# Rebalancing the Q/K three-way bf16 split between Pool and Vector, and retiming the FFN down-projection and next-half projection places

A Trainium2 kernel in raw Bass, reviewed for correctness before it was run.

## The reference

~~~python
import numpy as np
import jax
import jax.numpy as jnp
def _softmax(x, axis=-1):
    return jax.nn.softmax(x, axis=axis)
def _gelu(x):
    return jax.nn.gelu(x, approximate=True)
def _silu(x):
    return jax.nn.silu(x)
def _sigmoid(x):
    return jax.nn.sigmoid(x)
def _layernorm(x, axis=-1, eps=1e-05):
    m = jnp.mean(x, axis=axis, keepdims=True)
    v = jnp.var(x, axis=axis, keepdims=True)
    return (x - m) / jnp.sqrt(v + eps)
def _scatter_add(tgt, idx, src, axis=0):
    return tgt.at[idx].add(src)
def _segment_sum(src, seg, n):
    return jax.ops.segment_sum(src, seg, n)
kernel_name = 'mk_seq_preln_d1_jaxref_r8_a9734f'
def setup_inputs(seed: int=0):
    np.random.seed(seed)
    _w = jnp.asarray
    def _L0_attn_setup():
        import jax, jax.numpy as jnp
        import numpy as np
        D_MODEL = 128
        N_HEAD = 16
        HEAD_DIM = D_MODEL // N_HEAD
        D_INNER = 512
        N_LAYER = 4
        NEG = jnp.finfo(jnp.float32).min
        def _ln(x, w, b):
            m = x.mean(-1, keepdims=True)
            v = ((x - m) ** 2).mean(-1, keepdims=True)
            return (x - m) * jax.lax.rsqrt(v + 1e-06) * w + b
        def _pos_emb(k_len):
            pos = jnp.arange(k_len - 1, -1, -1, dtype=jnp.float32)
            inv = 1.0 / 10000.0 ** (jnp.arange(0, HEAD_DIM, 2, dtype=jnp.float32) / HEAD_DIM)
            s = pos[:, None] * inv[None, :]
            return jnp.concatenate([jnp.sin(s), jnp.cos(s)], axis=-1)
        def _rel_shift(x, q_len, k_len):
            B, H = (x.shape[0], x.shape[1])
            zp = jnp.zeros((B, H, q_len, 1), x.dtype)
            xp = jnp.concatenate([zp, x], axis=-1).reshape(B, H, k_len + 1, q_len)
            return xp[:, :, 1:, :].reshape(B, H, q_len, k_len)
        def _attn(xn, Wq, bq, Wk, bk, Wv, bv, Wo, bo, u):
            B, S, _ = xn.shape
            sh = lambda t: t.reshape(B, S, N_HEAD, HEAD_DIM).transpose(0, 2, 1, 3)
            q = sh(xn @ Wq.T + bq)
            k = sh(xn @ Wk.T + bk)
            v = sh(xn @ Wv.T + bv)
            scores = jnp.einsum('bhqd,bhkd->bhqk', q, k)
            r = _pos_emb(S)
            rel = jnp.einsum('bhqd,ld->bhql', q + u[None, :, None, :], r)
            scores = (scores + _rel_shift(rel, S, S)) * HEAD_DIM ** (-0.5)
            mask = jnp.arange(S)[None, :] > jnp.arange(S)[:, None]
            scores = jnp.where(mask[None, None], NEG, scores)
            p = jax.nn.softmax(scores, axis=-1)
            ctx = jnp.einsum('bhqk,bhkd->bhqd', p, v).transpose(0, 2, 1, 3).reshape(B, S, D_MODEL)
            return ctx @ Wo.T + bo
        key = jax.random.key(seed)
        ks = jax.random.split(key, 20)
        B, S = (4, 128)
        p = lambda k, shp, s=0.02: jax.random.normal(k, shp, dtype=jnp.float32) * s
        L = N_LAYER
        return {'x': jax.random.normal(ks[0], (B, S, D_MODEL), dtype=jnp.float32), 'Wq': p(ks[1], (L, D_MODEL, D_MODEL)), 'bq': jnp.zeros((L, D_MODEL)), 'Wk': p(ks[2], (L, D_MODEL, D_MODEL)), 'bk': jnp.zeros((L, D_MODEL)), 'Wv': p(ks[3], (L, D_MODEL, D_MODEL)), 'bv': jnp.zeros((L, D_MODEL)), 'Wo': p(ks[4], (L, D_MODEL, D_MODEL)), 'bo': jnp.zeros((L, D_MODEL)), 'u_bias': p(ks[5], (L, N_HEAD, HEAD_DIM), 0.02), 'W1': p(ks[6], (L, D_INNER, D_MODEL)), 'b1': jnp.zeros((L, D_INNER)), 'W2': p(ks[7], (L, D_MODEL, D_INNER)), 'b2': jnp.zeros((L, D_MODEL)), 'ln1_w': jnp.ones((L, D_MODEL)), 'ln1_b': jnp.zeros((L, D_MODEL)), 'ln2_w': jnp.ones((L, D_MODEL)), 'ln2_b': jnp.zeros((L, D_MODEL))}
    _L0_attn_in = _L0_attn_setup()
    def _L0_ffn_setup():
        import jax, jax.numpy as jnp
        import numpy as np
        import math
        D_MODEL, D_FF, N_EXPERTS, TOP_K, N_SHARED = (128, 512, 8, 2, 1)
        B, T = (4, 128)
        SCALE = 1.0 / math.sqrt(N_SHARED + TOP_K / N_EXPERTS)
        key = jax.random.key(seed)
        ks = jax.random.split(key, 10)
        s1 = 1.0 / math.sqrt(D_MODEL)
        s2 = 1.0 / math.sqrt(D_FF)
        return {'x': jax.random.normal(ks[0], (B, T, D_MODEL), dtype=jnp.float32), 'w_router': jax.random.normal(ks[1], (N_EXPERTS, D_MODEL), dtype=jnp.float32) * s1, 'W1': jax.random.normal(ks[2], (N_EXPERTS, D_FF, D_MODEL), dtype=jnp.float32) * s1, 'b1': jax.random.normal(ks[3], (N_EXPERTS, D_FF), dtype=jnp.float32) * 0.02, 'W2': jax.random.normal(ks[4], (N_EXPERTS, D_MODEL, D_FF), dtype=jnp.float32) * s2, 'b2': jax.random.normal(ks[5], (N_EXPERTS, D_MODEL), dtype=jnp.float32) * 0.02, 'Ws1': jax.random.normal(ks[6], (D_FF, D_MODEL), dtype=jnp.float32) * s1, 'bs1': jax.random.normal(ks[7], (D_FF,), dtype=jnp.float32) * 0.02, 'Ws2': jax.random.normal(ks[8], (D_MODEL, D_FF), dtype=jnp.float32) * s2, 'bs2': jax.random.normal(ks[9], (D_MODEL,), dtype=jnp.float32) * 0.02}
    _L0_ffn_in = _L0_ffn_setup()
    _d = {'L0_attn_x': _L0_attn_in['x'], 'L0_attn_Wq': _L0_attn_in['Wq'], 'L0_attn_bq': _L0_attn_in['bq'], 'L0_attn_Wk': _L0_attn_in['Wk'], 'L0_attn_bk': _L0_attn_in['bk'], 'L0_attn_Wv': _L0_attn_in['Wv'], 'L0_attn_bv': _L0_attn_in['bv'], 'L0_attn_Wo': _L0_attn_in['Wo'], 'L0_attn_bo': _L0_attn_in['bo'], 'L0_attn_u_bias': _L0_attn_in['u_bias'], 'L0_attn_W1': _L0_attn_in['W1'], 'L0_attn_b1': _L0_attn_in['b1'], 'L0_attn_W2': _L0_attn_in['W2'], 'L0_attn_b2': _L0_attn_in['b2'], 'L0_attn_ln1_w': _L0_attn_in['ln1_w'], 'L0_attn_ln1_b': _L0_attn_in['ln1_b'], 'L0_attn_ln2_w': _L0_attn_in['ln2_w'], 'L0_attn_ln2_b': _L0_attn_in['ln2_b'], 'L0_ffn_w_router': _L0_ffn_in['w_router'], 'L0_ffn_W1': _L0_ffn_in['W1'], 'L0_ffn_b1': _L0_ffn_in['b1'], 'L0_ffn_W2': _L0_ffn_in['W2'], 'L0_ffn_b2': _L0_ffn_in['b2'], 'L0_ffn_Ws1': _L0_ffn_in['Ws1'], 'L0_ffn_bs1': _L0_ffn_in['bs1'], 'L0_ffn_Ws2': _L0_ffn_in['Ws2'], 'L0_ffn_bs2': _L0_ffn_in['bs2']}
    _x0 = _d['L0_attn_x']
    _d['L0_attn_x'] = jax.random.normal(jax.random.fold_in(jax.random.key(seed), 1), (2, 1024, 128), dtype=_x0.dtype)
    del _x0
    return _d
def reference(L0_attn_x, L0_attn_Wq, L0_attn_bq, L0_attn_Wk, L0_attn_bk, L0_attn_Wv, L0_attn_bv, L0_attn_Wo, L0_attn_bo, L0_attn_u_bias, L0_attn_W1, L0_attn_b1, L0_attn_W2, L0_attn_b2, L0_attn_ln1_w, L0_attn_ln1_b, L0_attn_ln2_w, L0_attn_ln2_b, L0_ffn_w_router, L0_ffn_W1, L0_ffn_b1, L0_ffn_W2, L0_ffn_b2, L0_ffn_Ws1, L0_ffn_bs1, L0_ffn_Ws2, L0_ffn_bs2):
    def _L0_attn_ref(x, Wq, bq, Wk, bk, Wv, bv, Wo, bo, u_bias, W1, b1, W2, b2, ln1_w, ln1_b, ln2_w, ln2_b):
        import jax, jax.numpy as jnp
        import numpy as np
        D_MODEL = 128
        N_HEAD = 16
        HEAD_DIM = D_MODEL // N_HEAD
        D_INNER = 512
        N_LAYER = 4
        NEG = jnp.finfo(jnp.float32).min
        def _ln(x, w, b):
            m = x.mean(-1, keepdims=True)
            v = ((x - m) ** 2).mean(-1, keepdims=True)
            return (x - m) * jax.lax.rsqrt(v + 1e-06) * w + b
        def _pos_emb(k_len):
            pos = jnp.arange(k_len - 1, -1, -1, dtype=jnp.float32)
            inv = 1.0 / 10000.0 ** (jnp.arange(0, HEAD_DIM, 2, dtype=jnp.float32) / HEAD_DIM)
            s = pos[:, None] * inv[None, :]
            return jnp.concatenate([jnp.sin(s), jnp.cos(s)], axis=-1)
        def _rel_shift(x, q_len, k_len):
            B, H = (x.shape[0], x.shape[1])
            zp = jnp.zeros((B, H, q_len, 1), x.dtype)
            xp = jnp.concatenate([zp, x], axis=-1).reshape(B, H, k_len + 1, q_len)
            return xp[:, :, 1:, :].reshape(B, H, q_len, k_len)
        def _attn(xn, Wq, bq, Wk, bk, Wv, bv, Wo, bo, u):
            B, S, _ = xn.shape
            sh = lambda t: t.reshape(B, S, N_HEAD, HEAD_DIM).transpose(0, 2, 1, 3)
            q = sh(xn @ Wq.T + bq)
            k = sh(xn @ Wk.T + bk)
            v = sh(xn @ Wv.T + bv)
            scores = jnp.einsum('bhqd,bhkd->bhqk', q, k)
            r = _pos_emb(S)
            rel = jnp.einsum('bhqd,ld->bhql', q + u[None, :, None, :], r)
            scores = (scores + _rel_shift(rel, S, S)) * HEAD_DIM ** (-0.5)
            mask = jnp.arange(S)[None, :] > jnp.arange(S)[:, None]
            scores = jnp.where(mask[None, None], NEG, scores)
            p = jax.nn.softmax(scores, axis=-1)
            ctx = jnp.einsum('bhqk,bhkd->bhqd', p, v).transpose(0, 2, 1, 3).reshape(B, S, D_MODEL)
            return ctx @ Wo.T + bo
        h = x
        for l in range(N_LAYER):
            xn = _ln(h, ln1_w[l], ln1_b[l])
            a = _attn(xn, Wq[l], bq[l], Wk[l], bk[l], Wv[l], bv[l], Wo[l], bo[l], u_bias[l])
            h = h + a
            fn = _ln(h, ln2_w[l], ln2_b[l])
            ff = jax.nn.gelu(fn @ W1[l].T + b1[l], approximate=False) @ W2[l].T + b2[l]
            h = h + ff
        return h
    def _L0_ffn_ref(x, w_router, W1, b1, W2, b2, Ws1, bs1, Ws2, bs2):
        import jax, jax.numpy as jnp
        import numpy as np
        import math
        D_MODEL, D_FF, N_EXPERTS, TOP_K, N_SHARED = (128, 512, 8, 2, 1)
        B, T = (4, 128)
        SCALE = 1.0 / math.sqrt(N_SHARED + TOP_K / N_EXPERTS)
        logits = jnp.einsum('btd,ed->bte', x, w_router)
        probs = jax.nn.softmax(logits, axis=-1)
        vals, idx = jax.lax.top_k(probs, TOP_K)
        gates = jnp.sum(jax.nn.one_hot(idx, N_EXPERTS, dtype=x.dtype) * vals[..., None], axis=-2)
        hs = jax.nn.gelu(jnp.einsum('btd,fd->btf', x, Ws1) + bs1)
        acc = jnp.einsum('btf,df->btd', hs, Ws2) + bs2
        h = jax.nn.gelu(jnp.einsum('btd,efd->btef', x, W1) + b1)
        y = jnp.einsum('btef,edf->bted', h, W2) + b2
        acc = acc + jnp.einsum('bted,bte->btd', y, gates)
        return SCALE * acc
    x = L0_attn_x
    x = x + _L0_attn_ref(_layernorm(x, axis=-1), L0_attn_Wq, L0_attn_bq, L0_attn_Wk, L0_attn_bk, L0_attn_Wv, L0_attn_bv, L0_attn_Wo, L0_attn_bo, L0_attn_u_bias, L0_attn_W1, L0_attn_b1, L0_attn_W2, L0_attn_b2, L0_attn_ln1_w, L0_attn_ln1_b, L0_attn_ln2_w, L0_attn_ln2_b)
    x = x + _L0_ffn_ref(_layernorm(x, axis=-1), L0_ffn_w_router, L0_ffn_W1, L0_ffn_b1, L0_ffn_W2, L0_ffn_b2, L0_ffn_Ws1, L0_ffn_bs1, L0_ffn_Ws2, L0_ffn_bs2)
    return x
_drawn_inputs = setup_inputs
def setup_inputs(seed=0):
    import zlib
    import numpy as np
    out = dict(_drawn_inputs(seed))
    spreads = {'L0_attn_bq': (0.0, 0.8),
     'L0_attn_bk': (0.0, 2.0),
     'L0_attn_bv': (0.0, 0.331),
     'L0_attn_bo': (0.0, 0.1),
     'L0_attn_b1': (0.0, 0.303),
     'L0_attn_b2': (0.0, 0.1),
     'L0_attn_ln1_w': (1.0, 0.6),
     'L0_attn_ln1_b': (0.0, 0.8),
     'L0_attn_ln2_w': (1.0, 0.6),
     'L0_attn_ln2_b': (0.0, 0.8)}
    factors = {'L0_attn_Wq': 8.0,
     'L0_attn_Wk': 8.0,
     'L0_attn_Wv': 4.356,
     'L0_attn_u_bias': 34.1,
     'L0_ffn_b1': 22.301,
     'L0_ffn_b2': 8.0,
     'L0_ffn_bs1': 8.0,
     'L0_ffn_bs2': 5.965}
    for name, (base, spread) in spreads.items():
        noise = np.random.default_rng([zlib.crc32(name.encode()), seed]).standard_normal(out[name].shape)
        drawn = base * np.exp(spread * noise) if base else spread * noise
        out[name] = jnp.asarray(drawn.astype(out[name].dtype))
    for name, factor in factors.items():
        out[name] = (out[name] * factor).astype(out[name].dtype)
    return out
~~~

## The kernel before

This version passed the check below.

Parts that the change does not touch are left out, as marked.

~~~python
import concourse.bass as bass
from concourse import mybir
from contextlib import ExitStack
import numpy as np
F32 = mybir.dt.float32
BF16 = mybir.dt.bfloat16
I32 = mybir.dt.int32
ALU = mybir.AluOpType
ACT = mybir.ActivationFunctionType
AX = mybir.AxisListType
B, S, D = 2, 1024, 128
L, NH, DH = 4, 16, 8
FF, E = 512, 8
P = 128
QT = S // P
BLK = 512
NB = S // BLK
TB = BLK // P
G = 4
NQ = NH // G
FT = FF // P
NT = B * QT
EXPERTS = E + 1
SCALE = float(DH) ** -0.5
MOE_SCALE = 1.0 / float(np.sqrt(1 + 2 / E))
NEG = -3.0e38
EPS_OUT, EPS_LAYER = 1e-5, 1e-6
Q_PARTS = (0, 0, 0, 1, 1, 2)
K_PARTS = (0, 1, 2, 0, 1, 0)
Q_RUNS = ((0, 3, 0), (1, 2, 0), (2, 1, 0))
K_RUNS = ((0, 3, 1), (0, 2, 1), (0, 1, 1))
NP = len(Q_PARTS)
REL = NP * DH
SHIFT = 2 * REL
ROWS = SHIFT + 2
UNITS = [(0, 0), (0, 3), (0, 1), (0, 2), (1, 0), (1, 5), (1, 1), (1, 7), (1, 2), (1, 6), (1, 3), (1, 4)]
CHUNKS = [(1, 0, 256), (3, 0, 512), (4, 0, 512), (5, 0, 512), (0, 0, 128), (2, 0, 384), (5, 512, 256),
          (6, 0, 512), (6, 512, 384), (7, 0, 512), (4, 512, 128), (7, 512, 512)]
NU = len(UNITS)
AHEAD = NU + 3
FIRST_OF = [0, 4]
LAST_OF = [3, NU - 1]
WHOLE = 256
LAG = 2
RING = 4
V_COLS = DH + 1
A_USES, A_ACT, A_DVE = 10, 8, 2
A_POOL, A_SPLIT = 7, 6
D_USES, D_ACT, D_DVE = 16, 12, 4
NEWTON = 3
LN_OPS = 2 * QT + 2 + 4 * NEWTON
VA, VD = 8, 8
D_ROW = (4, 6)
D_CONTEXT, D_WO = (8, 9), (10, 11)
D_STATS, D_AGGR, D_NEWTON, D_CENTRE = (12, 13), 14, 15, (18, 19)
D_ROW2 = (19, 20)
D_TURN = (19, 20)
D_UP, D_GELU, D_DOWN = (21, 25), 29, (31, 35)
A_STATS, A_AGGR, A_NEWTON, A_CENTRE = (39, 40), 41, 42, (45, 46)
A_BLOCK = (47, 52)
A_HIGH, A_MIDDLE = (2, 4, 4), (5, 6, 7)
A_ADDS = (3, 4, 5, 5, 6, 7, 8)
PLACES = A_BLOCK[1] + A_ADDS[-1] + 1
ORDER = np.arange(P).reshape(NQ, G, DH).transpose(0, 2, 1).reshape(P)
def diagonal(u):
    b, t = UNITS[u]
    return t >= TB * b
def span(u):
    b, t = UNITS[u]
    first = max(0, t - TB * b) * P
    return first, BLK - first
MASKED = [u for u in range(NU) if diagonal(u)]
def build(nc, x_d, wa_d, va_d, wd_d, vd_d, rows_d, wr_d, we_d, be_d, ident_d, identb_d, maskb_d, rot_d, kst_d,
          out_d):
    ctx = ExitStack()
    with ctx:
        def sb(name, shape, dt=F32):
            return ctx.enter_context(nc.sbuf_tensor(name, shape, dt))
        def sem(name):
            return ctx.enter_context(nc.semaphore(name))
        scratch = nc.dram_tensor("split_scratch", [B, 3, 3, D, S], BF16, kind="Internal").ap()
# ... lines 82 to 89 left out
        rot = sb("rot", [P, 2, S])
        split = sb("split", [P, NB, 3, 3, BLK], BF16)
        work = sb("work", [P, NB, 4, BLK])
        wa = sb("wa", [P, 4, D])
        va = sb("va", [P, VA])
# ... lines 95 to 128 left out
        gates_e = sb("gates_e", [P, EXPERTS, NT])
        flat = work[:, :, :, :].rearrange("p a b c -> p (a b c)")
        x2_t = flat[:, 0:NT * P]
        gates_t = flat[0:EXPERTS, NT * P:2 * NT * P]
        def bank(name):
            return ctx.enter_context(nc.psum_tensor(name, [P, 512], F32))
# ... lines 135 to 148 left out
        exp_done = sem("exp_done")
        mask_done = sem("mask_done")
        pv_done = sem("pv_done")
        pv_read = sem("pv_read")
        max_ready = sem("max_ready")
        max_done = sem("max_done")
        merged = sem("merged")
        small_ready = sem("small_ready")
        small_read = sem("small_read")
        neg_done = sem("neg_done")
        rden_done = sem("rden_done")
        bias_sum = sem("bias_sum")
        a_ready, a_act, a_dve_n = sem("a_ready"), sem("a_act"), sem("a_turned2")
        a_turned = sem("a_turned")
        a_split = [sem(f"a_split{n}") for n in range(NB)]
        a_pool = [sem(f"a_pool{n}") for n in range(NB)]
        a_normed, d_normed = sem("a_normed"), sem("d_normed")
        d_ready, d_act, d_dve = sem("d_ready"), sem("d_act"), sem("d_dve")
        d_gelu = sem("d_gelu")
        bias_added = sem("bias_added")
        ln_a, ln_d, ln_x = sem("ln_a"), sem("ln_d"), sem("ln_x")
        x_normed = sem("x_normed")
        xt_ready, xt_read = sem("xt_ready"), sem("xt_read")
        router_done, router = sem("router_done"), sem("router")
        router_exp = sem("router_exp")
        gates_ready, gates_read = sem("gates_ready"), sem("gates_read")
        b2_ready, b2_read = sem("b2_ready"), sem("b2_read")
        we_in = [sem("we_in0"), sem("we_in1")]
        up_ready, gelu_done = sem("up_ready"), sem("gelu_done")
        down_ready, acc_done = sem("down_ready"), sem("acc_done")
        gate_copied = sem("gate_copied")
# ... lines 180 to 196 left out
        def load_stacks(sp, H, s):
            b = H[1]
            ch = slice(s * G * DH, (s + 1) * G * DH)
            for what, dst, row, runs in ((0, q_stack, 0, Q_RUNS), (1, q_stack, REL, Q_RUNS),
                                         (2, k_stack, 0, K_RUNS)):
                for first, count, step in runs:
                    parts = scratch[b, first:first + (count if step else 1), what, ch, :]\
                        .rearrange("i (d g) t -> i d (g t)", g=G)
                    n = count * DH
                    sp.dma_start(dst[row:row + n, s, :, :].rearrange("p g t -> p (g t)"),
                                 parts.broadcast_to((count, DH, G * S))).then_inc(stack_in[s], 16)
                    row += n
        N_STACK = 16 * 3 * len(Q_RUNS)
        def load_shift(sp, q, s, par):
            sp.wait_ge(neg_done, q * 2 + 2)
            for i in range(2):
                sp.dma_start(q_stack[SHIFT + i:SHIFT + i + 1, s, :, :].rearrange("o g (t c) -> o (g t) c", c=P),
                             neg_top[:, par, i, :]).then_inc(shift_in[s], 16)
        def store_split(sp, H):
            if not isinstance(H[0], int) or H[0] > 0:
                for s in range(NQ):
                    sp.wait_ge(stack_in[s], (H[0] - 1) * N_STACK + 16)
            for n in range(NB):
                for what, ready in ((0, 0), (1, 2), (2, 1)):
                    sp.wait_ge(a_pool[n], H[0] * A_POOL + 5 + ready + 1)
                    sp.dma_start(scratch[H[1], :, what, :, n * BLK:(n + 1) * BLK].rearrange("a c t -> c a t"),
                                 split[:, n, :, what, :]).then_inc(split_out, 16)
            sp.wait_ge(split_out, (H[0] + 1) * (16 * 3 * NB) + 16)
        def load_a_weights(sp, l):
            if isinstance(l, int):
                w, v = wa_d[l], va_d[l]
            else:
                w = wa_d[bass.ds(l, 1)].rearrange("o p n -> (o p) n")
                v = va_d[bass.ds(l, 1)].rearrange("o p n -> (o p) n")
            sp.dma_start(wa[:, :, :].rearrange("p a n -> p (a n)"), w).then_inc(wa_in, 16)
            sp.dma_start(va[:, 0:VA - 1], v).then_inc(wa_in, 16)
        def load_d_weights(sp, l):
            if isinstance(l, int):
                w, v, r = wd_d[l], vd_d[l], rows_d[l:l + 1]
            else:
                w = wd_d[bass.ds(l, 1)].rearrange("o p n -> (o p) n")
                v = vd_d[bass.ds(l, 1)].rearrange("o p n -> (o p) n")
# ... lines 239 to 245 left out
        N_WA, N_WD = 32, 80
        def sp_half(sp, H, b, layer, before=True, more=True):
            nxt = (H + 1, 1 - b)
            if more and b == 1:
                for done, count in ((a_act, A_ACT), (a_dve_n, A_DVE), (a_ready, A_USES)):
                    sp.wait_ge(done, (H + 1) * count)
                    sp.sem_inc(passed, 1)
# ... lines 253 to 268 left out
            if before and b == 0:
# ... lines 270 to 272 left out
                load_d_weights(sp, layer)
        def statistics(dve, chain, base, src, t0, n, eps, stages=(0, 1, 2, 3)):
            for half in range(2):
                if half in stages:
                    for t in range(half * n // 2, (half + 1) * n // 2):
                        nc.vector.bn_stats(stats[:, t, :], src[:, t0 + t, :]).then_inc(chain, 1)
            if 2 in stages:
                dve.wait_ge(chain, base + n)
# ... lines 281 to 286 left out
        def first_root(dve, chain, base, n, eps):
            dve.wait_ge(chain, base + 2 * n)
            nc.vector.tensor_scalar(var[:, 0:n], moments[:, 0:n, 1], float(eps), None, ALU.add).then_inc(chain, 1)
            dve.wait_ge(chain, base + 2 * n + 1)
            nc.vector.tensor_scalar(rstd[:, 0:n].bitcast(I32), var[:, 0:n].bitcast(I32), -0.5, float(0x5f3759df),
                                    ALU.mult, ALU.add).then_inc(chain, 1)
        def newton_steps(eng, ops, chain, base, n):
            v, r, w = var[:, 0:n], rstd[:, 0:n], newton[:, 0:n]
            for i in range(NEWTON):
# ... lines 296 to 301 left out
                eng.sem_inc(passed, 1)
                ops.tensor_scalar(w, w, -0.5, 1.5, ALU.mult, ALU.add).then_inc(chain, 1)
                eng.wait_ge(chain, k + 3)
                ops.tensor_tensor(r, r, w, ALU.mult).then_inc(chain, 1)
        def centre(dst, src, t, ts):
            return nc.vector.tensor_scalar(dst[:, t, :], src[:, ts, :], moments[:, t, 0:1], rstd[:, t:t + 1],
                                           ALU.subtract, ALU.mult)
        def norm_steps(dve, p, H, b, chain, places, normed):
            stat, aggr, newt, cent = places
# ... lines 311 to 322 left out
        def a_dve(dve, p, H, b, layer):
            norm_steps(dve, p, H, b, ln_a, (A_STATS, A_AGGR, A_NEWTON, A_CENTRE), a_normed)
            if p == A_NEWTON:
                dve.wait_ge(wa_in, (layer + 1) * N_WA)
                nc.vector.tensor_tensor(va[:, 7:8], va[:, 3:4], va[:, 4:5], ALU.add).then_inc(bias_sum, 1)
                dve.wait_ge(bias_sum, H + 1)
                for n in range(NB):
                    dve.wait_ge(a_pool[n], H * A_POOL + 1)
            for n in range(NB):
                tok = slice(n * BLK, (n + 1) * BLK)
                if p == A_BLOCK[n] + 2:
                    dve.wait_ge(a_act, H * A_ACT + 4 * n + 2)
                    nc.vector.scalar_tensor_tensor(work[:, n, 2, :], work[:, n, 0, :], va[:, 2:3], rot[:, 0, tok],
                                                   ALU.add, ALU.mult).then_inc(a_turned, 1)
                    dve.wait_ge(a_ready, H * A_USES + 5 * n + 3)
                    nc.vector.scalar_tensor_tensor(work[:, n, 3, :], bank_proj[:, :], va[:, 7:8],
                                                   rot[:, 1, tok], ALU.add, ALU.mult).then_inc(a_dve_n, 1)
        def a_pe(pe, p, H, b, layer, first=False):
            for n in range(NB):
                j = p - A_BLOCK[n]
                if not 0 <= j < 5:
                    continue
                if j == 3:
                    pe.wait_ge(a_dve_n, H * A_DVE + n + 1)
                elif j > 0 or n > 0:
                    pe.wait_ge(a_act, H * A_ACT + 4 * n + (0, 1, 2, 0, 3)[j])
                elif not first:
                    pe.wait_ge(d_dve, (H - 1) * D_DVE)
                if j == 0:
                    pe.wait_ge(a_normed, H * NB + n + 1)
                    for t in range(TB):
                        last = nc.tensor.transpose(bank_proj[:, t * P:(t + 1) * P], centred[:, n * TB + t, :],
                                                   ident[:, :])
                elif j < 4:
                    if j == 1 and n == 0:
                        pe.wait_ge(wa_in, (layer + 1) * N_WA)
                    last = nc.tensor.matmul(bank_proj[:, :], wa[:, j - 1, :], xn_t[:, n * BLK:(n + 1) * BLK],
                                            start=True, stop=True)
                else:
                    for t in range(TB):
                        tt = n * TB + t
# ... lines 364 to 366 left out
        PARTS = ((0, 0), (2, 1), (1, 2))
        def a_act_steps(act, p, H, b, layer):
            for n in range(NB):
                j = p - A_BLOCK[n]
                pool = H * A_POOL + 1
                if 0 <= j < 5 and j != 2:
                    if n == 0 and j == 0:
                        act.wait_ge(wa_in, (layer + 1) * N_WA)
                    if j == 0:
                        act.wait_ge(a_pool[n], pool)
                    act.wait_ge(a_ready, H * A_USES + 5 * n + j + 1)
                    if j == 0:
                        nc.scalar.activation(xn_t[:, n * BLK:(n + 1) * BLK], bank_proj[:, :], ACT.Identity,
                                             bias=va[:, 6:7], scale=va[:, 5:6]).then_inc(a_act, 1)
                    elif j == 4:
                        nc.scalar.activation(values[:, b, n * TB:(n + 1) * TB, :, 0:DH],
                                             bank_proj[:, :].rearrange("p (t h d) -> p t h d", t=TB, d=DH),
                                             ACT.Copy).then_inc(a_act, 1)
                    else:
                        i = (j - 1) // 2
                        nc.scalar.activation(work[:, n, i, :], bank_proj[:, :], ACT.Identity, bias=va[:, i:i + 1])\
                          .then_inc(a_act, 1)
                for i, (what, src) in enumerate(PARTS):
                    if j == A_HIGH[i]:
                        if n == 0 and i == 0:
                            act.wait_ge(split_out, H * (16 * 3 * NB) + 16)
                        if what == 1:
                            act.wait_ge(a_pool[n], pool + 1)
                        else:
                            act.wait_ge(a_act, H * A_ACT + 4 * n + 2 + i)
                        nc.scalar.activation(split[:, n, 0, what, :], work[:, n, src, :], ACT.Copy)\
                          .then_inc(a_split[n], 1)
                for i, (what, src) in enumerate(PARTS):
                    if j == A_MIDDLE[i]:
                        act.wait_ge(a_pool[n], pool + 2 + i)
                        nc.scalar.activation(split[:, n, 1, what, :], work[:, n, src, :], ACT.Copy)\
                          .then_inc(a_split[n], 1)
        def a_pool_steps(pool, p, H, b):
            if p == A_NEWTON:
                newton_steps(pool, nc.gpsimd, ln_a, H * LN_OPS, QT)
            for n in range(NB):
                j = p - A_BLOCK[n]
                act_n = H * A_SPLIT
                for k in range(7):
                    if j != A_ADDS[k]:
                        continue
                    if k == 0:
                        pool.wait_ge(a_turned, H * NB + n + 1)
                        pool.wait_ge(a_dve_n, H * A_DVE + n + 1)
                        out, x, y, op = work[:, n, 2, :], work[:, n, 2, :], work[:, n, 3, :], ALU.add
                    else:
                        low, i = divmod(k - 1, 3)
                        what, src = PARTS[i]
                        pool.wait_ge(a_split[n], act_n + 3 * low + i + 1)
                        x, y, op = work[:, n, src, :], split[:, n, low, what, :], ALU.subtract
                        out = split[:, n, 2, what, :] if low else x
                    nc.gpsimd.tensor_tensor(out, x, y, op).then_inc(a_pool[n], 1)
        def d_pe(pe, p, H, b, layer, last_half=False):
            for n in range(NB):
                tok = slice(n * TB, (n + 1) * TB)
                if p == D_CONTEXT[n]:
                    if n == 0:
                        if last_half:
                            pe.wait_ge(d_dve, H * D_DVE)
                        else:
                            pe.wait_ge(a_act, (H + 2) * A_ACT - A_ACT)
                        pe.wait_ge(small_read, n_small(H * NQ + NQ - 1, 2) - last_half)
                        pe.wait_ge(wd_in, (layer + 1) * N_WD)
                    else:
                        pe.wait_ge(d_act, H * D_ACT + n)
                    for t in range(TB):
# ... lines 438 to 450 left out
                if p == D_TURN[n]:
                    pe.wait_ge(d_normed, H * NB + n + 1)
                    if n:
                        pe.wait_ge(d_act, H * D_ACT + 3)
                    else:
                        pe.wait_ge(d_dve, H * D_DVE + 2)
                    for t in range(TB):
                        last = nc.tensor.transpose(bank_proj[:, t * P:(t + 1) * P], centred[:, n * TB + t, :],
                                                   ident[:, :])
                    last.then_inc(d_ready, 1)
                f = p - D_UP[n]
                if 0 <= f < FT:
                    pe.wait_ge(d_act, H * D_ACT + 4 + FT * n + f)
                    nc.tensor.matmul(bank_proj[:, :], w1[:, f * P:(f + 1) * P], d_t[:, n * BLK:(n + 1) * BLK],
                                     start=True, stop=True).then_inc(d_ready, 1)
                t = p - D_DOWN[n]
                if 0 <= t < TB:
                    if t == 0:
                        pe.wait_ge(d_gelu, H * NB + n + 1)
                        if n:
                            pe.wait_ge(d_dve, H * D_DVE + 3)
                    for f in range(FT):
                        last = nc.tensor.matmul(bank_proj[:, t * P:(t + 1) * P], inner[n][:, f, t * P:(t + 1) * P],
                                                w2[:, f, :], start=f == 0, stop=f == FT - 1)
                    if t == TB - 1:
                        last.then_inc(d_ready, 1)
        def d_act_steps(act, p, H, b, layer):
            for n in range(NB):
                blk = slice(n * BLK, (n + 1) * BLK)
                if p == D_CONTEXT[n]:
                    if n == 0:
                        act.wait_ge(wd_in, (layer + 1) * N_WD)
# ... lines 483 to 485 left out
                if p == D_TURN[n]:
                    act.wait_ge(d_ready, H * D_USES + 5 + n)
                    nc.scalar.activation(d_t[:, blk], bank_proj[:, :], ACT.Identity, bias=vd[:, 2:3],
                                         scale=vd[:, 1:2]).then_inc(d_act, 1)
                f = p - D_UP[n]
                if 0 <= f < FT:
                    act.wait_ge(d_ready, H * D_USES + 7 + FT * n + f)
                    nc.scalar.activation(inner[n][:, f, :], bank_proj[:, :], ACT.Identity, bias=vd[:, 3 + f:4 + f])\
                      .then_inc(d_act, 1)
                if p == D_GELU:
                    act.wait_ge(d_act, H * D_ACT + 4 + FT * NB)
                    nc.scalar.activation(inner[n][:, :, :], inner[n][:, :, :], ACT.Gelu).then_inc(d_gelu, 1)
        def d_dve_steps(dve, p, H, b):
            def add_in(n):
                dst = h[:, b * QT + n * TB:b * QT + (n + 1) * TB, :]
                nc.vector.tensor_tensor(dst, dst, bank_proj[:, :].rearrange("p (t c) -> p t c", t=TB), ALU.add)\
                  .then_inc(d_dve, 1)
            for n in range(NB):
                if p == D_WO[n]:
                    dve.wait_ge(bias_added, H * 2 * NB + n + 1)
                    dve.wait_ge(d_ready, H * D_USES + 3 + n)
                    add_in(n)
                if p == D_STATS[n]:
                    dve.wait_ge(d_dve, H * D_DVE + n + 1)
                if p == D_DOWN[n] + TB - 1:
                    dve.wait_ge(bias_added, H * 2 * NB + NB + n + 1)
                    dve.wait_ge(d_ready, H * D_USES + 7 + FT * NB + n)
                    add_in(n)
                if p == A_STATS[n]:
                    dve.wait_ge(d_dve, H * D_DVE + NB + n + 1)
            norm_steps(dve, p, H, b, ln_d, (D_STATS, D_AGGR, D_NEWTON, D_CENTRE), d_normed)
        def d_pool_steps(pool, p, H, b, layer):
            if p == D_NEWTON:
                newton_steps(pool, nc.gpsimd, ln_d, H * LN_OPS, QT)
            for i, places in enumerate((D_ROW, D_ROW2)):
                for n in range(NB):
                    if p == places[n]:
                        if i == 0 and n == 0:
                            pool.wait_ge(wd_in, (layer + 1) * N_WD)
                        if i == 0:
                            pool.wait_ge(a_normed, H * NB + NB)
                        else:
                            pool.wait_ge(d_normed, H * NB + NB)
                        dst = h[:, b * QT + n * TB:b * QT + (n + 1) * TB, :]
                        nc.gpsimd.tensor_tensor(dst, dst, rows[:, i:i + 1, :].broadcast_to((P, TB, D)), ALU.add)\
                          .then_inc(bias_added, 1)
        def slot_of(v_rel):
            quad, c = divmod(v_rel, NU)
            return quad % NQ, quad % 2, c
        def pe_pass1(pe, H, v_rel):
# ... lines 536 to 541 left out
        def pe_pass1_one(pe, item):
# ... lines 543 to 545 left out
            mm = nc.tensor.matmul(bank_max[g % 2][:, 0:n], q_stack[0:SHIFT, s, g, qt * P:(qt + 1) * P],
                                  k_stack[0:SHIFT, s, g, k0:k0 + n], start=True, stop=not has_diagonal)
            if has_diagonal:
                mm = nc.tensor.matmul(bank_max[g % 2][:, n - P:n], ident_b[:, :], mask_b[:, :],
                                      start=False, stop=True)
            mm.then_inc(max_ready, 1)
        def dve_pass1(dve, H, v_rel, midway=None):
            s, par, c = slot_of(v_rel)
            qt, k0, n = CHUNKS[c]
            v = H * (NQ * NU) + v_rel
            dst = top if k0 == 0 else top2
            for g in range(G):
                dve.wait_ge(max_ready, n_max(v, g))
# ... lines 559 to 565 left out
        def pe_top(pe, q, par, small):
            pe.wait_ge(merged, q + 1)
            if small is not None:
                pe.wait_ge(small_read, small - 1)
            nc.tensor.transpose(bank_small[0:G * QT, 0:P], top[:, par, :, :].rearrange("p g t -> p (g t)"),
                                ident[:, :]).then_inc(small_ready, 1)
        def dve_top(dve, q, par, s, small):
            dve.wait_ge(small_ready, small)
            if q is not None:
                dve.wait_ge(neg_done, q * 2)
            dst = neg_top[:, par, :, :]
            nc.vector.tensor_scalar(dst[:, 0, :], bank_small[0:G * QT, 0:P], -1.0, None, ALU.mult).then_inc(neg_done, 1)
            qq = 0 if q is None else q
            dve.wait_ge(neg_done, qq * 2 + 1)
            nc.vector.scalar_tensor_tensor(dst[:, 1, :], bank_small[0:G * QT, 0:P], -1.0, dst[:, 0, :], ALU.mult,
                                           ALU.subtract).then_inc(neg_done, 1)
            dve.wait_ge(neg_done, qq * 2 + 2)
            dve.sem_inc(small_read, 1)
        def pe_scores(pe, H, s, u):
# ... lines 585 to 587 left out
            if u == 0:
                pe.wait_ge(shift_in[s], (H + 1) * 32 + (16 if s == NQ - 1 else 0))
            return [(q, s, u, g, t, b * BLK + first, n) for g in range(G)]
        def pe_score_one(pe, item):
# ... lines 592 to 595 left out
        def act_exps(act, H, s, u, midway):
# ... lines 597 to 599 left out
            for g in range(G):
# ... lines 601 to 603 left out
                if g == 1:
                    midway()
        def pool_mask(pool, H, s, u):
            q = H * NQ + s
            pool.wait_ge(exp_done, n_exp(q, u, G - 1))
            pool.sem_inc(passed, 1)
            tile = probs[:, u % RING, :, 0:P]
            nc.gpsimd.affine_select(out=tile, in_=tile, compare_op=ALU.is_ge, fill=0.0, base=0,
                                    pattern=[[0, G], [1, P]], channel_multiplier=-1).then_inc(mask_done, 1)
        def pe_pv(pe, q, b, s, u, halves=(0, 1)):
            blk, t = UNITS[u]
            first, n = span(u)
            cut = n // 2 if n > WHOLE else 0
            if 0 in halves and cut or 1 in halves and not cut:
                if diagonal(u):
                    pe.wait_ge(mask_done, n_mask(q, u))
                else:
                    pe.wait_ge(exp_done, n_exp(q, u, G - 1))
                if u == FIRST_OF[blk]:
                    pe.wait_ge(pv_read, n_pv_read(q - 1, blk))
            for i, (lo, hi) in enumerate(((0, cut), (cut, n))):
                if i not in halves or lo == hi:
                    continue
                for g in range(G):
                    last = nc.tensor.matmul(bank_pv[blk][32 * g:32 * g + V_COLS, first + lo:first + hi],
# ... lines 629 to 637 left out
        def pe_tail(pe, q, blk, before):
# ... lines 639 to 643 left out
            last.then_inc(small_ready, 1)
        def dve_tail(dve, q, s, blk, ready):
            dve.wait_ge(small_ready, ready)
            got = bank_small[:, :].rearrange("p (t g c) -> p t g c", t=TB, g=G)
            nc.vector.reciprocal(rden[:, :, :], got[:, :, :, DH]).then_inc(rden_done, 1)
# ... lines 649 to 655 left out
        def pe_half(pe, H, b, layers, before=True, more=True):
            def place(p):
                if before:
                    d_pe(pe, p, H - 1, 1 - b, layers[0])
                if more:
                    a_pe(pe, p, H + 1, 1 - b, layers[2])
            for s in range(NQ):
                for u in range(NU):
                    q = H * NQ + s
                    scores = pe_scores(pe, H, s, u)
                    v_rel = s * NU + u + AHEAD
                    maxes = pe_pass1(pe, H, v_rel) if v_exists(more, v_rel) else [None] * G
                    def pv(half):
                        if u >= LAG:
                            pe_pv(pe, q, b, s, u - LAG, half)
                        elif s > 0 or before:
                            pe_pv(pe, q - 1, b if s else 1 - b, (s - 1) % NQ, u - LAG + NU, half)
                    late = before and 2 * (s * NU + u) == D_GELU + 1
                    for g, (a, m) in enumerate(zip(scores, maxes)):
                        if not late or g < 2:
                            pe_score_one(pe, a)
                        if m:
                            pe_pass1_one(pe, m)
                        if g == 1:
                            pv((0,))
                            place(2 * (s * NU + u))
                    pv((1,))
                    if late:
                        pe_score_one(pe, scores[2])
                        pe_score_one(pe, scores[3])
                    if u == TAIL0:
                        pe_tail(pe, q, 0, n_small(q, 0) - 1)
                    if u == TOP and (more or s < NQ - 1):
                        pe_top(pe, q + 1, (s + 1) % 2, n_small(q, 1))
                    if u == TAIL1 and (s > 0 or before):
                        pe_tail(pe, q - 1, 1, n_small(q - 1, 2) - 1)
                    place(2 * (s * NU + u) + 1)
        def act_half(act, H, b, layers, before=True, more=True):
            def place(p):
                if before:
                    d_act_steps(act, p, H - 1, 1 - b, layers[0])
                if more:
                    a_act_steps(act, p, H + 1, 1 - b, layers[2])
            for s in range(NQ):
                for u in range(NU):
                    q = H * NQ + s
                    act_exps(act, H, s, u, lambda: place(2 * (s * NU + u)))
                    if u == RAW0:
                        act_pv_out(act, q, 0)
                    if u == RAW1 and (s > 0 or before):
                        act_pv_out(act, q - 1, 1)
                    place(2 * (s * NU + u) + 1)
        def dve_half(dve, H, b, layers, before=True, more=True):
            def place(p):
                if before:
                    d_dve_steps(dve, p, H - 1, 1 - b)
                if more:
                    a_dve(dve, p, H + 1, 1 - b, layers[2])
            for s in range(NQ):
                for u in range(NU):
                    q = H * NQ + s
                    v_rel = s * NU + u + AHEAD
                    if v_exists(more, v_rel):
                        dve_pass1(dve, H, v_rel, lambda: place(2 * (s * NU + u)))
                    else:
                        place(2 * (s * NU + u))
                    if u == TAIL0:
                        dve_tail(dve, q, s, 0, n_small(q, 0))
                    if u == TOP and (more or s < NQ - 1):
                        dve.wait_ge(shift_in[(s - 1) % NQ], (H + 1) * 32 if s > 0 else H * 32 + 16)
                        dve_top(dve, q + 1, (s + 1) % 2, (s + 1) % NQ, n_small(q, 1))
                    if u == TAIL1 and (s > 0 or before):
                        dve_tail(dve, q - 1, (s - 1) % NQ, 1, n_small(q - 1, 2))
                    place(2 * (s * NU + u) + 1)
        def pool_half(pool, H, b, layers, before=True, more=True):
            def place(p):
                if before:
                    d_pool_steps(pool, p, H - 1, 1 - b, layers[0])
                if more:
                    a_pool_steps(pool, p, H + 1, 1 - b)
            for s in range(NQ):
                for u in range(NU):
                    place(2 * (s * NU + u))
                    if diagonal(u):
                        pool_mask(pool, H, s, u)
                    place(2 * (s * NU + u) + 1)
        def run_halves(eng, half):
            half(eng, 0, 0, (0, 0, 0), before=False)
# ... lines 744 to 747 left out
        LAST = 2 * L - 1
        LAST_Q = 2 * L * NQ - 1
        up_banks = [bank_score[0], bank_score[1], bank_max[0], bank_max[1]]
        down_banks = bank_pv
        INIT = 5
        ROUTER_STEPS = 5 + 3 * E + 3
        N_CONST = 16 * (7 + NQ * G)
        WE = 2 * FF
# ... lines 756 to 759 left out
        def _(sp):
# ... lines 761 to 766 left out
            sp.sem_inc(shift_in[NQ - 1], 16)
            for dst, src in ((ident[:, :], ident_d), (ident_b[:, :], identb_d), (mask_b[:, :], maskb_d),
                             (rot[:, :, :], rot_d), (wr[:, :], wr_d), (b2_rows[:, :], be_d[:, 0:D]),
                             (be[:, :, :], be_d[:, D:D + FF].rearrange("e (p f) -> p e f", p=P))):
                sp.dma_start(dst, src).then_inc(const_in, 16)
            for s in range(NQ):
                for g in range(G):
# ... lines 774 to 798 left out
        @block.gpsimd
        def _(pool):
            for n in range(NB):
                pool.sem_inc(a_pool[n], 1)
            for p in range(PLACES):
                a_pool_steps(pool, p, 0, 0)
            run_halves(pool, pool_half)
            for p in range(PLACES):
                d_pool_steps(pool, p, LAST, 1, L - 1)
        @block.scalar
        def _(act):
# ... lines 810 to 924 left out
        def _(dve):
# ... lines 926 to 951 left out
            x_again = probs[:, 0:2, :, :].rearrange("p a g n -> p (a g n)")[:, 0:NT * D]\
                .rearrange("p (t c) -> p t c", c=D)
            nc.vector.tensor_tensor(h[:, :, :], h[:, :, :], x_again, ALU.add).then_inc(ln_x, 1)
            n_x += NT + 1
            dve.wait_ge(ln_x, n_x)
# ... lines 957 to 970 left out
            step(nc.vector.tensor_tensor(logit[:, :, :], got, one_col[:, :].unsqueeze(2).broadcast_to((P, NT, E)),
                                         ALU.subtract))
            dve.wait_ge(router_exp, 1)
            step(nc.vector.tensor_reduce(one_col[:, :], prob_e[:, :, :], AX.X, ALU.add))
            step(nc.vector.reciprocal(one_col[:, :], one_col[:, :]))
            step(nc.vector.tensor_tensor(prob_e[:, :, :], prob_e[:, :, :],
                                         one_col[:, :].unsqueeze(2).broadcast_to((P, NT, E)), ALU.mult))
            for o in range(E):
                other = prob_e[:, :, o:o + 1]
                last = None
                if o > 0:
                    last = nc.vector.tensor_tensor(cmp[:, :, 0:o], other.broadcast_to((P, NT, o)),
                                                   prob_e[:, :, 0:o], ALU.is_gt)
                if last is not None:
                    step(last)
                else:
                    step(nc.vector.memset(rank[:, :, :], 0.0))
                step(nc.vector.tensor_tensor(cmp[:, :, o:E], other.broadcast_to((P, NT, E - o)), prob_e[:, :, o:E],
                                             ALU.is_ge))
                step(nc.vector.tensor_tensor(rank[:, :, :], rank[:, :, :], cmp[:, :, :], ALU.add))
            step(nc.vector.tensor_scalar(cmp[:, :, :], rank[:, :, :], 2.5, None, ALU.is_lt))
            step(nc.vector.tensor_tensor(gates[:, :, 0:E], cmp[:, :, :], prob_e[:, :, :], ALU.mult))
# ... lines 993 to 1041 left out
def kernel(**inp):
# ... lines 1043 to 1045 left out
    A = {k[8:]: v for k, v in a.items() if k.startswith("L0_attn_")}
    M = {k[7:]: v for k, v in a.items() if k.startswith("L0_ffn_")}
# ... lines 1048 to 1069 left out
    for name, v in given.items():
        v = np.ascontiguousarray(v)
        arrays[f"in_{name}"] = v
        ap = nc.dram_tensor(f"in_{name}", v.shape, mybir.dt.from_np(v.dtype), kind="ExternalInput").ap()
        args.append(ap.bitcast(BF16) if v.dtype == np.uint16 else ap)
    args.append(nc.dram_tensor("out", (B, S, D), F32, kind="ExternalOutput").ap())
# ... lines 1076 to 1079 left out
~~~

## The change

The three-way bf16 split of q, turned q and k was a chain of seven Pool operations per block. The change moves the rotary add and the first subtraction for q and k to the Vector engine, signalled through a new semaphore pair `a_sub`, and leaves four operations on Pool. It also issues all four down-projection tiles of block 0 at one place, ahead of the delayed scores. The layer norm, projection and split steps then start three places earlier and finish four places earlier.

~~~diff
--- before.py
+++ after.py
@@ -44,9 +44,9 @@
 LAG = 2
 RING = 4
 V_COLS = DH + 1
 A_USES, A_ACT, A_DVE = 10, 8, 2
-A_POOL, A_SPLIT = 7, 6
+A_POOL, A_SPLIT, A_SUB = 4, 6, 3
 D_USES, D_ACT, D_DVE = 16, 12, 4
 NEWTON = 3
 LN_OPS = 2 * QT + 2 + 4 * NEWTON
 VA, VD = 8, 8
@@ -54,13 +54,15 @@
 D_CONTEXT, D_WO = (8, 9), (10, 11)
 D_STATS, D_AGGR, D_NEWTON, D_CENTRE = (12, 13), 14, 15, (18, 19)
 D_ROW2 = (19, 20)
 D_TURN = (19, 20)
-D_UP, D_GELU, D_DOWN = (21, 25), 29, (31, 35)
-A_STATS, A_AGGR, A_NEWTON, A_CENTRE = (39, 40), 41, 42, (45, 46)
-A_BLOCK = (47, 52)
-A_HIGH, A_MIDDLE = (2, 4, 4), (5, 6, 7)
-A_ADDS = (3, 4, 5, 5, 6, 7, 8)
+D_UP, D_GELU = (21, 25), 29
+D_DOWN = ((31, 31, 31, 31), (32, 33, 34, 35))
+A_STATS, A_AGGR, A_NEWTON, A_CENTRE = (36, 37), 38, 39, (42, 43)
+A_BLOCK = (44, 49)
+A_HIGH, A_MIDDLE = (2, 4, 4), (4, 6, 6)
+A_SUBS = (3, 3, 5)
+A_ADDS = (5, 5, 7, 7)
 PLACES = A_BLOCK[1] + A_ADDS[-1] + 1
 ORDER = np.arange(P).reshape(NQ, G, DH).transpose(0, 2, 1).reshape(P)
 def diagonal(u):
     b, t = UNITS[u]
@@ -160,8 +162,9 @@
         bias_sum = sem("bias_sum")
         a_ready, a_act, a_dve_n = sem("a_ready"), sem("a_act"), sem("a_turned2")
         a_turned = sem("a_turned")
         a_split = [sem(f"a_split{n}") for n in range(NB)]
+        a_sub = [sem(f"a_sub{n}") for n in range(NB)]
         a_pool = [sem(f"a_pool{n}") for n in range(NB)]
         a_normed, d_normed = sem("a_normed"), sem("d_normed")
         d_ready, d_act, d_dve = sem("d_ready"), sem("d_act"), sem("d_dve")
         d_gelu = sem("d_gelu")
@@ -217,9 +220,9 @@
                 for s in range(NQ):
                     sp.wait_ge(stack_in[s], (H[0] - 1) * N_STACK + 16)
             for n in range(NB):
                 for what, ready in ((0, 0), (1, 2), (2, 1)):
-                    sp.wait_ge(a_pool[n], H[0] * A_POOL + 5 + ready + 1)
+                    sp.wait_ge(a_pool[n], H[0] * A_POOL + 2 + ready + 1)
                     sp.dma_start(scratch[H[1], :, what, :, n * BLK:(n + 1) * BLK].rearrange("a c t -> c a t"),
                                  split[:, n, :, what, :]).then_inc(split_out, 16)
             sp.wait_ge(split_out, (H[0] + 1) * (16 * 3 * NB) + 16)
         def load_a_weights(sp, l):
@@ -336,8 +339,20 @@
                                                    ALU.add, ALU.mult).then_inc(a_turned, 1)
                     dve.wait_ge(a_ready, H * A_USES + 5 * n + 3)
                     nc.vector.scalar_tensor_tensor(work[:, n, 3, :], bank_proj[:, :], va[:, 7:8],
                                                    rot[:, 1, tok], ALU.add, ALU.mult).then_inc(a_dve_n, 1)
+                for k in range(3):
+                    if p != A_BLOCK[n] + A_SUBS[k]:
+                        continue
+                    if k == 0:
+                        dve.wait_ge(a_turned, H * NB + n + 1)
+                        dve.wait_ge(a_dve_n, H * A_DVE + n + 1)
+                        out, y, op = work[:, n, 2, :], work[:, n, 3, :], ALU.add
+                    else:
+                        what, src = PARTS[k - 1]
+                        dve.wait_ge(a_split[n], H * A_SPLIT + k)
+                        out, y, op = work[:, n, src, :], split[:, n, 0, what, :], ALU.subtract
+                    nc.vector.tensor_tensor(out, out, y, op).then_inc(a_sub[n], 1)
         def a_pe(pe, p, H, b, layer, first=False):
             for n in range(NB):
                 j = p - A_BLOCK[n]
                 if not 0 <= j < 5:
@@ -390,37 +405,35 @@
                     if j == A_HIGH[i]:
                         if n == 0 and i == 0:
                             act.wait_ge(split_out, H * (16 * 3 * NB) + 16)
                         if what == 1:
-                            act.wait_ge(a_pool[n], pool + 1)
+                            act.wait_ge(a_sub[n], H * A_SUB + 1)
                         else:
                             act.wait_ge(a_act, H * A_ACT + 4 * n + 2 + i)
                         nc.scalar.activation(split[:, n, 0, what, :], work[:, n, src, :], ACT.Copy)\
                           .then_inc(a_split[n], 1)
                 for i, (what, src) in enumerate(PARTS):
                     if j == A_MIDDLE[i]:
-                        act.wait_ge(a_pool[n], pool + 2 + i)
+                        if i < 2:
+                            act.wait_ge(a_sub[n], H * A_SUB + 2 + i)
+                        else:
+                            act.wait_ge(a_pool[n], pool + 1)
                         nc.scalar.activation(split[:, n, 1, what, :], work[:, n, src, :], ACT.Copy)\
                           .then_inc(a_split[n], 1)
         def a_pool_steps(pool, p, H, b):
             if p == A_NEWTON:
                 newton_steps(pool, nc.gpsimd, ln_a, H * LN_OPS, QT)
             for n in range(NB):
                 j = p - A_BLOCK[n]
                 act_n = H * A_SPLIT
-                for k in range(7):
+                for k in range(4):
                     if j != A_ADDS[k]:
                         continue
-                    if k == 0:
-                        pool.wait_ge(a_turned, H * NB + n + 1)
-                        pool.wait_ge(a_dve_n, H * A_DVE + n + 1)
-                        out, x, y, op = work[:, n, 2, :], work[:, n, 2, :], work[:, n, 3, :], ALU.add
-                    else:
-                        low, i = divmod(k - 1, 3)
-                        what, src = PARTS[i]
-                        pool.wait_ge(a_split[n], act_n + 3 * low + i + 1)
-                        x, y, op = work[:, n, src, :], split[:, n, low, what, :], ALU.subtract
-                        out = split[:, n, 2, what, :] if low else x
+                    low = k > 0
+                    what, src = PARTS[k - 1 if low else 2]
+                    pool.wait_ge(a_split[n], act_n + 3 + k)
+                    x, y, op = work[:, n, src, :], split[:, n, int(low), what, :], ALU.subtract
+                    out = split[:, n, 2, what, :] if low else x
                     nc.gpsimd.tensor_tensor(out, x, y, op).then_inc(a_pool[n], 1)
         def d_pe(pe, p, H, b, layer, last_half=False):
             for n in range(NB):
                 tok = slice(n * TB, (n + 1) * TB)
@@ -462,10 +475,11 @@
                 if 0 <= f < FT:
                     pe.wait_ge(d_act, H * D_ACT + 4 + FT * n + f)
                     nc.tensor.matmul(bank_proj[:, :], w1[:, f * P:(f + 1) * P], d_t[:, n * BLK:(n + 1) * BLK],
                                      start=True, stop=True).then_inc(d_ready, 1)
-                t = p - D_DOWN[n]
-                if 0 <= t < TB:
+                for t in range(TB):
+                    if p != D_DOWN[n][t]:
+                        continue
                     if t == 0:
                         pe.wait_ge(d_gelu, H * NB + n + 1)
                         if n:
                             pe.wait_ge(d_dve, H * D_DVE + 3)
@@ -506,9 +520,9 @@
                     dve.wait_ge(d_ready, H * D_USES + 3 + n)
                     add_in(n)
                 if p == D_STATS[n]:
                     dve.wait_ge(d_dve, H * D_DVE + n + 1)
-                if p == D_DOWN[n] + TB - 1:
+                if p == D_DOWN[n][TB - 1]:
                     dve.wait_ge(bias_added, H * 2 * NB + NB + n + 1)
                     dve.wait_ge(d_ready, H * D_USES + 7 + FT * NB + n)
                     add_in(n)
                 if p == A_STATS[n]:
@@ -680,17 +694,19 @@
                             pv((0,))
                             place(2 * (s * NU + u))
                     pv((1,))
                     if late:
+                        place(2 * (s * NU + u) + 1)
                         pe_score_one(pe, scores[2])
                         pe_score_one(pe, scores[3])
                     if u == TAIL0:
                         pe_tail(pe, q, 0, n_small(q, 0) - 1)
                     if u == TOP and (more or s < NQ - 1):
                         pe_top(pe, q + 1, (s + 1) % 2, n_small(q, 1))
                     if u == TAIL1 and (s > 0 or before):
                         pe_tail(pe, q - 1, 1, n_small(q - 1, 2) - 1)
-                    place(2 * (s * NU + u) + 1)
+                    if not late:
+                        place(2 * (s * NU + u) + 1)
         def act_half(act, H, b, layers, before=True, more=True):
             def place(p):
                 if before:
                     d_act_steps(act, p, H - 1, 1 - b, layers[0])
~~~

## The check

The check is the build for the chip, then a run in the instruction-level simulator with its race detector on. The run must end, and the outputs must be finite and agree with the reference within bounds. The ways it can end:

A. it passes
B. a data race: two accesses to the same memory (SBUF, PSUM or DRAM) that nothing orders, a PSUM bank conflict among them
C. a semaphore race: a wait that different increments can meet, or an increment or clear that is not ordered with a wait and can change what the wait sees
D. deadlock or hang: instructions wait on each other for ever, whether the build finds the cycle, the simulator stops, or the run times out
E. NaN or inf turns up in an output or on the way
F. wrong values: finite, but they differ from the reference by more than the check allows
G. a read of memory that was never written or still holds another tile's data, or an access out of bounds
H. the build refuses the kernel: no space, an operand or instruction that the hardware rules do not allow, or a check of the builder such as low-precision accumulation
I. the chip stops the program with an error

## The review, before the run

**Split chain, counts (most at risk).** `A_HIGH=(2,4,4)` and `A_MIDDLE=(4,6,6)` make Scalar raise `a_split[n]` in this order: high q (1), high k (2), high turned (3), mid q (4), mid k (5), mid turned (6). At j=4 the HIGH loop precedes the MIDDLE loop, so the order holds.
- Vector waits `H * A_SPLIT + k`: k=1 for high q, k=2 for high k. These match.
- Pool waits `act_n + 3 + k`: 3 is high turned, then 4, 5, 6 are the mids. With `PARTS[k - 1 if low else 2]` the operands are turned, q, k, turned. These match.
- Scalar waits on `a_sub`: +1 is the add, +2 the q subtraction, +3 the k subtraction. The third middle waits `pool + 1` = 4H+2. Pool's initial increment plus k=0 gives 4H+2.
- `store_split` waits 4H+3, 4H+5 and 4H+4 for what=0, 1, 2. Pool reaches these after k=1, k=3 and k=2, which write exactly those low parts.

Each of these semaphores is raised by one engine in program order, so no wait can be met by a different increment.

**Hazards on `work` and `split`.**
- Row 0: Vector's rotary read precedes its in-place subtraction, and the k=0 wait on `a_turned` covers it. Scalar's high read is covered by `a_split` +1.
- Row 1: Vector subtracts only after high k. Scalar's mid k waits for `a_sub` +3.
- Row 2: the Vector add, Scalar high, Pool subtraction, Scalar mid and Pool low are linked one by one.
- In the split chain, row 3 is now written and read only by Vector, with a wait on `a_dve_n` between.
- Pool reads rows 0 and 1 after Vector's write through Scalar: `a_sub`, then mid, then `a_split`.
- Reuse in the next half: Scalar at j=0 and Vector at `A_NEWTON` wait for `a_pool[n]` at 4H+1. That implies the last Pool step, hence every `a_sub` and `a_split` step before it.
- `split` is rewritten only after the `split_out` wait. The stores behind that follow Pool, which follows Vector's reads.

**Deadlock by place.** Block 0 occupies places 44–51, block 1 49–56.
- Block 0: Scalar high q 46, Vector 47, Scalar 48, Vector and Pool 49, Scalar 50, Pool 51.
- Block 1: 51, 52, 53, 54, 55, 56.

Each cross-engine wait in the split chain points to an earlier place. Even places fall mid-unit, after two exponentials, and odd places at unit end, so no wait needs a later score. Pool at 54 runs before its unit's mask and needs only Scalar's place 53. The old schedule already ran the projection steps at both parities. `PLACES` becomes 57, below the 96 available.

**Down projection.** Place 31 holds all four tiles of block 0. They wait for `d_gelu`, raised at 29 after every up read of `bank_proj`. `d_ready` still rises once per block, so the 15 and 16 that Vector awaits hold. Block 1 at 32 waits `d_dve` 4H+3 from Vector's add at 31. Block 1's add at 35 precedes `A_STATS=(36, 37)`. In the late unit (index 15), `place(31)` comes before scores 2 and 3. It needs only a GELU issued at the end of unit 14, so there is no cycle. `if not late` prevents a second call.

**`bank_proj`.** The first transposes at 44 wait for all `d_dve` of the previous D phase. Accumulation groups stay consecutive, so starting a group cannot disturb an unfinished one.

**Legality and numerics.** The Vector operations have fp32 and bf16 SBUF inputs, both starting at partition 0, so the differing-quadrant hang in the Trainium skill's VectorE page does not arise. The arithmetic and its order per value are unchanged. `PARTS` is a closure variable set before any call. Two extra semaphores are harmless.

**Least trust.** The Sync queue's order is partly hidden: Vector now needs `wa_in` at place 39 instead of 42. The visible guard opens `sp_half`, ahead of the shift loads and stores, and waits only for the A phase finished in the previous half, so the weights should arrive in time.

Chances: A 88, B 3, C 1, D 4, E 0.5, F 1.5, G 0.5, H 1, I 0.5.
Forecast: A.

## The result

The version passed the check.

## Which parts matter

Each of these was run through the same check:

- the change without its part at lines 340 to 394 (from `def a_pe(pe, p, H, b, layer, first=False):`) of the kernel before: deadlocked ("DeadlockException: Deadlock detected! / simulate(): machine quiescent with 55 timeline(s) still parked — deadlock: /   core 0 I-14995: parked on SemWait { wait: SyncWait { sync_type: semaphore, id: 129, ant_name: Some("a_act"), wait_mode: sem_ge_imm, wait_value: Some(6), wait_reg: None }, receive_overhead_ns: 7 }")
- the change without its part at lines 401 to 422 (from `act.wait_ge(a_pool[n], pool + 2 + i)`) of the kernel before: was refused by the build ("IndexError: tuple index out of range /   line 1094, in kernel: build(nc, *args) /   line 817, in build: @block.gpsimd")

## Why

**The evidence.** The version passed. Two runs with a part left out show how tightly its pieces depend on each other.

**Run without lines 340 to 394.** Vector loses its three steps. Scalar's high part of turned q waits again for `act.wait_ge(a_pool[n], pool + 1)`, while the shorter Pool chain stays.

- On Scalar at place 48 (block 0, j=4) the order is high k, which brings `a_split[0]` to 2, then that wait, then high turned.
- On Pool at place 49 the order is `pool.wait_ge(a_split[n], act_n + 3 + k)`, then the subtraction that raises `a_pool`.
- With H=0, Scalar needs `a_pool[0]` at 2. Pool must raise it, and Pool needs a third `a_split[0]` that lies behind Scalar's wait. Neither can move.

The printed wait is `a_act` at 6. With `A_ACT` = 8 that value means H=0, and `4 * n + 2` gives block 1. Scalar stopped at place 48 leaves `a_act` at 4. PE then stops on 5 at block 1's j=1, and Scalar itself is on `a_pool`. Vector's wait at place 51 is thus the one in the shown code that fits. The message names no engine, so this is a consequence of the cycle, read from the code.

In the full change the cycle is absent. Vector raises `a_sub` at j=3, and Scalar waits for `H * A_SUB + 1` at j=4.

**Run without lines 401 to 422.** The old `for k in range(7)` indexes a four-entry `A_ADDS`, and the build stops with an IndexError. This shows a coupling of table and loop and says nothing about ordering.

**Counts.**
- `a_split[n]` rises in the order high q, high k, high turned, mid q, mid k, mid turned, because the HIGH loop precedes the MIDDLE loop at j=4. Vector's `H * A_SPLIT + k` (1, 2) and Pool's `act_n + 3 + k` (3 to 6) name exactly those.
- `a_pool[n]` starts at 1 and gains 4 a half. `store_split` waits for 4H+3, 4H+5 and 4H+4, the counts after the low parts of q, turned q and k.
- A slip: keeping `+ 5 + ready + 1` would ask for 6 at H=0, where the count stops at 5. The store would hang (not run).

**Data order.** Row 2 of `work` passes from Vector's add to Scalar, Pool, Scalar and Pool, with a wait at each handover. In row 0, Vector's in-place subtraction comes after its own rotary read, because the k=0 step waits for `a_turned`. Vector's in-place subtraction in row 1 waits for the half's second `a_split`. The next half's `a_pool[n]` wait at 4H+1 needs the last Pool step, and every `a_sub` and `a_split` step stands before that one.

**Down projection.** Block 0's four tiles at place 31 wait for `d_gelu`, which follows every read of `bank_proj` by the up steps. Block 1 at 32 waits for `d_dve` at 4H+3. `if not late` keeps place 31 from running twice. A second run would add a `d_ready`, so later waits would be met early (not run).

**Not settled.** No run takes out the down-projection retiming, the earlier `A_BLOCK`, or any single wait. The pass covers the left-out Sync lines, including the earlier need for `wa_in`, but the text shown does not explain them. Whether the kernel became faster is not shown.

## On a chip

No chip run is shown, so the pass leaves actual engine timing and speed open. The Trainium skill's SBUF page says a Vector instruction with two SBUF inputs contends with a Pool instruction that reads SBUF; the three moved operations are of that kind, so they can delay the remaining Pool steps there without changing any value.

## The review in hindsight

The forecast was right. What decided it was deriving the order of the six `a_split` increments from the HIGH and MIDDLE loops and matching each Vector, Pool and Sync wait to a number. The place-by-place walk then showed that every cross-engine wait in the split chain points to an earlier place. The deadlock run shows that a mismatch in this chain stops the kernel: with Vector's steps out and Scalar's old wait on `a_pool` back, the shorter Pool chain closes a cycle.

One detail was not named. In the late unit, `place(31)` also moves ahead of any `pe_tail` or `pe_top` that falls in that unit, and the review named only scores 2 and 3. The reason it gave, that place 31 needs only a GELU issued at the end of unit 14, applies to those calls too: in the shown code, PE waits at place 31 for `d_gelu` alone. The place it trusted least, Vector's earlier wait for `wa_in`, turned out to hold; the lines that would prove it are left out.

## What to carry to other kernels

When steps of a chain move to another engine, list the new order of every semaphore's increments and recompute each absolute wait on it, including waits in store routines elsewhere. Then walk the engines in code order and look for a wait whose producer stands behind another wait on the first engine: the run without Vector's steps deadlocked in just that way. Check also that loop bounds follow the schedule tables they index, since the run that kept the old seven-step loop was refused by the build.
